# A change to a kernel

A Trainium2 kernel in raw Bass. Each change is traced through the code before it is run; then its result is given, and at the end why.

## The inputs

From the reference program:

~~~python
kernel_name = 'mk_adj_resnorm_d2_adj_r2_2b12ed'
_drawn_inputs = setup_inputs
def setup_inputs(seed: int=0):
    np.random.seed(seed)
    _w = jnp.asarray
    def _rec_inputs():
        import jax
        import jax.numpy as jnp
        _gk = jax.random.key(seed)
        x = -0.000929 + 1 * jax.random.normal(jax.random.fold_in(_gk, 1), (2048, 128), jnp.float32)
        _w = (1.0 + jnp.arange(2048, dtype=jnp.float32)) ** (-0.5)
        _w = _w / _w.mean()
        _pij = jnp.clip(0.000976562 * _w[:, None] * _w[None, :], 0.0, 1.0)
        _a = jax.random.uniform(jax.random.fold_in(_gk, 2), (2048, 2048)) < _pij
        _a = jnp.logical_or(_a, jnp.eye(2048, dtype=bool))
        _af = _a.astype(jnp.float32)
        _af = _af * jax.random.uniform(jax.random.fold_in(_gk, 3), (2048, 2048), jnp.float32, 0.05, 1)
        adj = _af
        return (x, adj)
    x, adj = _rec_inputs()
    def _L0_gnn_setup():
        import jax, jax.numpy as jnp
        import numpy as np
        N = 4096
        D = 128
        key = jax.random.key(seed)
        kx, ka, kw1, kw2 = jax.random.split(key, 4)
        x = jax.random.normal(kx, (N, D), dtype=jnp.float32)
        A = jax.random.uniform(ka, (N, N), dtype=jnp.float32)
        s = 0.05
        W1 = jax.random.normal(kw1, (D, D), dtype=jnp.float32) * s
        b1 = jnp.zeros((D,), dtype=jnp.float32)
        W2 = jax.random.normal(kw2, (D, D), dtype=jnp.float32) * s
        b2 = jnp.zeros((D,), dtype=jnp.float32)
        return {'x': x, 'A': A, 'W1': W1, 'b1': b1, 'W2': W2, 'b2': b2}
    _L0_gnn_all = _L0_gnn_setup()
    _L0_gnn_in = {k: v for k, v in _L0_gnn_all.items() if k in ('W1', 'b1', 'W2', 'b2')}
    del _L0_gnn_all
    def _L1_gnn_setup():
        import jax, jax.numpy as jnp
        import numpy as np
        N = 4096
        F_IN = 128
        FILTERS = 128
        EDGE_PROB = 0.004
        key = jax.random.key(seed)
        k_x, k_a, k_w1, k_w2, k_w3 = jax.random.split(key, 5)
        x = jax.random.normal(k_x, (N, F_IN), dtype=jnp.float32)
        A = (jax.random.uniform(k_a, (N, N)) < EDGE_PROB).astype(jnp.float32)
        scale = 1.0 / np.sqrt(F_IN)
        W1 = jax.random.normal(k_w1, (F_IN, FILTERS), dtype=jnp.float32) * scale
        W2 = jax.random.normal(k_w2, (F_IN, FILTERS), dtype=jnp.float32) * scale
        W3 = jax.random.normal(k_w3, (F_IN, FILTERS), dtype=jnp.float32) * scale
        return {'x': x, 'A': A, 'W1': W1, 'W2': W2, 'W3': W3}
    _L1_gnn_all = _L1_gnn_setup()
    _L1_gnn_in = {k: v for k, v in _L1_gnn_all.items() if k in ('W1', 'W2', 'W3')}
    del _L1_gnn_all
    return {'x': x, 'adj': adj, 'L0_gnn_W1': _L0_gnn_in['W1'], 'L0_gnn_b1': _L0_gnn_in['b1'], 'L0_gnn_W2': _L0_gnn_in['W2'], 'L0_gnn_b2': _L0_gnn_in['b2'], 'L1_gnn_W1': _L1_gnn_in['W1'], 'L1_gnn_W2': _L1_gnn_in['W2'], 'L1_gnn_W3': _L1_gnn_in['W3']}
def setup_inputs(seed=0):
    import zlib
    import numpy as np
    out = dict(_drawn_inputs(seed))
    spreads = {'L0_gnn_b1': (0.0, 0.1), 'L0_gnn_b2': (0.0, 0.1)}
    factors = {}
    for name, (base, spread) in spreads.items():
        noise = np.random.default_rng([zlib.crc32(name.encode()), seed]).standard_normal(out[name].shape)
        drawn = base * np.exp(spread * noise) if base else spread * noise
        out[name] = jnp.asarray(drawn.astype(out[name].dtype))
    for name, factor in factors.items():
        out[name] = (out[name] * factor).astype(out[name].dtype)
    return out
~~~

## The kernel

This version passes the check below. Lines that stand in the diff are not repeated here, as marked.

~~~python
from contextlib import ExitStack
import concourse.bass as bass
from concourse import mybir
P = 128
N = 2048
D = 128
TILES = N // P
CHUNK = 512
CHUNKS = N // CHUNK
TPC = CHUNK // P
GROUPS = 4
STREAMED = TILES // GROUPS - 1
BLOCKS = GROUPS * STREAMED
RING = 4
HOPS = 5
NORMED = (1, 4)
# ... lines 17 to 24 stand in the diff
ACT = mybir.ActivationFunctionType
# ... lines 26 to 44 stand in the diff
        if at in after:
            steps.append(after[at])
    return steps
STEPS = all_steps()
def streamed(k):
    return k % (STREAMED + 1) != STREAMED
# ... lines 51 to 71 stand in the diff
            for n in shape[1:]:
                size *= n
            place[0] += (size + 31) // 32 * 32
            return nc.alloc_sbuf_tensor_at(name, shape, dt, offset=at)
        def psum(name, shape, dt=F32):
            return ctx.enter_context(nc.psum_tensor(name, shape, dt))
# ... lines 78 to 85 stand in the diff
        ring_high = sb("ring_high", [P, RING, CHUNK], F32R)
        ring_low = sb("ring_low", [P, RING, CHUNK], F32R)
        operand_high = sb("operand_high", [P, 2, TILES, D], F32R)
        operand_low = sb("operand_low", [P, 2, TILES, D], F32R)
# ... lines 90 to 98 stand in the diff
        variance = sb("variance", [P, TPC])
        neg_mean = sb("neg_mean", [P, TPC])
        exponent = sb("exponent", [P, TPC])
        rstd = sb("rstd", [P, TPC])
        shift = sb("shift", [P, TPC])
        filters = psum("filters", [P, CHUNKS, CHUNK])
        pair = psum("pair", [P, 2, CHUNK])
        turned = psum("turned", [P, TPC, D])
# ... lines 107 to 121 stand in the diff
        low_used = sem("low_used")
        resident_high_ready = sem("resident_high_ready")
        resident_low_ready = sem("resident_low_ready")
        lift_high_ready = sem("lift_high_ready")
        lift_low_ready = sem("lift_low_ready")
        chunk_summed = sem("chunk_summed")
        chunk_evacuated = sem("chunk_evacuated")
        post_multiplied = sem("post_multiplied")
        operand_high_ready = sem("operand_high_ready")
        operand_low_ready = sem("operand_low_ready")
        residual_added = sem("residual_added")
        stats_ready = sem("stats_ready")
        moments_ready = sem("moments_ready")
        variance_ready = sem("variance_ready")
        exponent_ready = sem("exponent_ready")
# ... lines 137 to 142 stand in the diff
        last_hop_groups = [slice(c * TPC, (c + 1) * TPC) for c in range(CHUNKS - 1)]
        last_hop_groups += [slice(t, t + half_tiles) for t in range(TILES - TPC, TILES, half_tiles)]
        last_banks = [weighted, turned]
        whole_groups = len(NORMED) * CHUNKS - 1
        def sums_of(hop, c):
            if hop in (0, 1, 4):
                return filters[:, c, :]
            if hop == 2:
                return filters[:, 3, :] if c == 2 else pair[:, c % 3, :]
            return pair[:, (c + 1) % 2, :]
        def operands(hop, c):
# ... lines 154 to 195 stand in the diff
        def _(pool):
            nc.gpsimd.memset(ident[:], 0.0).then_inc(ident_zero, 1)
            pool.wait_ge(ident_zero, 1)
            nc.gpsimd.affine_select(out=ident[:], in_=ident[:], compare_op=ALU.not_equal, fill=1.0, base=0,
                                    pattern=[[-1, P]], channel_multiplier=1).then_inc(ident_ready, 1)
            nc.gpsimd.memset(exponent[:], -0.5).then_inc(exponent_ready, 1)
            pool.wait_ge(exponent_ready, 1)
            def root(n, part):
                pool.wait_ge(variance_ready, n + 1)
                nc.gpsimd.tensor_tensor(rstd[:, part], variance[:, part], exponent[:, part], ALU.pow
# ... lines 206 to 233 stand in the diff
                elif hop == 2:
                    pe.wait_ge(residual_added, CHUNKS)
            def post(hop, c):
                pe.wait_ge(chunk_evacuated, hop * CHUNKS + c + 1)
                if (hop, c) == (1, 0):
                    pe.wait_ge(ident_ready, 1)
                elif (hop, c) == (3, 0):
                    pe.wait_ge(layer_1_in, 16)
                elif (hop, c) == (0, 0):
                    pe.wait_ge(layer_0_in, 16)
                bank_free(hop, c)
                for t in range(TPC):
                    tile = chunk_t[:, t * P:(t + 1) * P]
                    if hop in (0, 3):
                        w = V3 if hop else W2
                        last = nc.tensor.matmul(weighted[:, t, :], tile, par[:, w:w + D], start=True, stop=True)
                    else:
                        last = nc.tensor.transpose(turned[:, t, :], tile, ident[:])
                last.then_inc(post_multiplied, 1)
# ... lines 253 to 263 stand in the diff
                    first, last = k == 0 and hop != 4, k == TILES - 1
                if i < STREAMED:
                    a_high, a_low = ring_high[:, n % RING, :], ring_low[:, n % RING, :]
                    pe.wait_ge(high_ready, n + 1)
# ... lines 268 to 281 stand in the diff
                if k == TILES - 1:
                    used.then_inc(chunk_summed, 1)
            pe.wait_ge(warm_ready, 1)
            for _ in range(WARM):
                nc.tensor.matmul(turned[:, 0, :], chunk_t[:, 0:P], chunk_t[:, 0:P], start=True, stop=True)
            n = 0
            for at, (hop, c, k) in enumerate(STEPS):
                for h in range(HOPS):
                    for chunk in range(CHUNKS):
# ... lines 291 to 299 stand in the diff
                elif c == 0 and k % TPC == 0 and k != WIDE:
                    pe.wait_ge(operand_low_ready, operands(hop - 1, k // TPC))
                tile_products(hop, c, k, n)
                n += streamed(k)
            pe.wait_ge(residual_added, residuals(HOPS - 1, CHUNKS - 2))
            for half in range(HALVES):
                pe.wait_ge(chunk_evacuated, HOPS * CHUNKS + half)
                for t in range(half_tiles):
                    k = half * half_tiles + t
                    last = nc.tensor.transpose(last_banks[half][:, t, :], chunk_t[:, k * P:(k + 1) * P], ident[:])
                last.then_inc(post_multiplied, 1)
# ... lines 311 to 333 stand in the diff
                    source = turned[:] if hop == 2 else weighted[:]
# ... lines 335 to 361 stand in the diff
            n = 0
            for hop, c, k in STEPS:
# ... lines 364 to 374 stand in the diff
                        act.wait_ge(high_used, n - RING + 1)
                        act.wait_ge(low_ready, n - RING + 1)
                    if k == WIDE:
                        act.wait_ge(chunk_summed, hop * CHUNKS + c + 1)
                        source = sums_of(hop, c)
                    else:
                        if hop == 0:
                            act.wait_ge(adj_in[c][j * STREAMED + i], 16)
                        source = adj[:, c, j * STREAMED + i, :]
                    nc.scalar.activation(ring_high[:, n % RING, :], source, ACT.Copy).then_inc(high_ready, 1)
                    n += 1
                elif hop == 0:
                    act.wait_ge(resident_in[c][j], 16)
                    nc.scalar.activation(resident_high[:, c, j, :], resident_raw[:, c, j, :], ACT.Copy
                                         ).then_inc(resident_high_ready, 1)
            for n in range(ITEMS, ITEMS + OVERHANG):
                visits(n)
            act.wait_ge(chunk_summed, HOPS * CHUNKS)
            act.wait_ge(post_multiplied, HOPS * CHUNKS - 1)
            for half in range(HALVES):
                part = slice(half * half_tiles * P, (half + 1) * half_tiles * P)
                nc.scalar.activation(chunk_t[:, part], filters[:, CHUNKS - 1, part], ACT.Copy, scale=1.0 / 3.0
                                     ).then_inc(chunk_evacuated, 1)
        @block.vector
        def _(dve):
# ... lines 400 to 418 stand in the diff
                    dve.wait_ge(shift_ready, min(n, whole_groups))
                part = slice(at, at + count)
                nc.vector.tensor_scalar(neg_mean[:, part], moments[:, part, 0], -1.0, None, ALU.mult)
                nc.vector.tensor_scalar(variance[:, part], moments[:, part, 1], EPS, None, ALU.add
                                        ).then_inc(variance_ready, 1)
            def operand_tiles(hop, c):
                part = slice(c * TPC, (c + 1) * TPC)
                dve.wait_ge(operand_high_ready, operands(hop, c))
                high, low = operand_high[:, (hop + 1) % 2, part, :], operand_low[:, (hop + 1) % 2, part, :]
# ... lines 428 to 438 stand in the diff
                        residual(hop, c)
# ... lines 440 to 452 stand in the diff
            n = 0
            for hop, c, k in STEPS:
# ... lines 455 to 466 stand in the diff
                        dve.wait_ge(low_used, n - RING + 1)
                    dve.wait_ge(high_ready, n + 1)
                    source = sums_of(hop, c) if k == WIDE else adj[:, c, j * STREAMED + i, :]
                    nc.vector.tensor_tensor(ring_low[:, n % RING, :], source, ring_high[:, n % RING, :].bitcast(F32),
# ... lines 471 to 477 stand in the diff
            for n in range(ITEMS, ITEMS + OVERHANG):
                visits(n)
            groups = [range(t.start, t.stop) for t in last_hop_groups[-HALVES:]]
            for half, tiles in enumerate(groups):
                part = nodes[:, tiles.start:tiles.stop, :]
                dve.wait_ge(post_multiplied, HOPS * CHUNKS + half)
# ... lines 484 to 499 stand in the diff
    from concourse.bass_utils import run_bass_kernel_spmd
# ... lines 501 to 511 stand in the diff
    ins = [nc.dram_tensor(name, a.shape, F32, kind="ExternalInput").ap() for name, a in arrays.items()]
    out_rows = nc.dram_tensor("out_rows", (P, TILES, D), F32, kind="ExternalOutput").ap()
    graph_layers(nc, *ins, out_rows)
    r = run_bass_kernel_spmd(nc, [arrays], core_ids=[0])
    return np.asarray(r.results[0]["out_rows"]).transpose(1, 0, 2).reshape(N, D)
~~~

## The check

Each version is built for the chip and then run in the instruction-level simulator with its race detector on. The run must end, and the outputs must be finite and agree with the reference within bounds. A version can fail by a data race, a semaphore race, a deadlock, NaN or inf, wrong values, a read of memory that it has not written, or a refusal by the build. The simulator fills memory that was never written with NaN and refuses most reads of bytes that still belong to an earlier tile.

## Change 1, to the kernel above

~~~diff
--- before.py
+++ after.py
@@ -17,8 +17,10 @@
 HALVES = 2
 EPS = 1e-5
 WIDE = TILES
+LIFTS = {0: 0, 2: 1, 3: 2}
 X_GROUPS = ((0, 1), (1, 4), (4, 8), (8, 12), (12, 16))
-WARM = 9
+WARM = 7
+IN_FLIGHT = 16
 F32 = mybir.dt.float32
 F32R = mybir.dt.float32r
 ALU = mybir.AluOpType
@@ -26,19 +28,20 @@
 W2, B1, B2 = 0, D, D + 1
 V3 = B2 + 1
 PARAMS = V3 + D
+AHEAD = {1: 8, 2: 12}
+WIDE_AFTER = {(0, 1): 9, (2, 0): 9, (2, 1): 11}
 def tile_order(hop):
-    if hop != 2:
-        return [(hop, c, k) for c in range(CHUNKS) for k in range(TILES)]
-    early = TILES - TPC
-    order = [(hop, c, k) for c in (0, 1) for k in range(early)]
-    order += [(hop, c, k) for c in (0, 1) for k in range(early, TILES)]
-    return order + [(hop, c, k) for c in (2, 3) for k in range(TILES)]
-def wide_after(hop, c):
-    return {(2, 0): 9, (2, 1): 11}.get((hop, c), 7)
+    last = [(hop, c, k) for c in (2, 3) for k in range(TILES)]
+    if hop == 0:
+        return [(hop, c, g + t) for g in range(0, TILES, TPC) for c in (0, 1) for t in range(TPC)] + last
+    early, ahead = TILES - TPC, AHEAD.get(hop, 0)
+    order = [(hop, 0, k) for k in range(early)] + [(hop, 1, k) for k in range(ahead)]
+    order += [(hop, 0, k) for k in range(early, TILES)] + [(hop, 1, k) for k in range(ahead, TILES)]
+    return order + last
 def all_steps():
     order = [step for hop in range(HOPS) for step in tile_order(hop)]
-    after = {order.index((hop, c, TILES - 1)) + wide_after(hop, c): (hop, c, WIDE)
-             for hop in (2, 3) for c in range(CHUNKS)}
+    after = {order.index((hop, c, TILES - 1)) + WIDE_AFTER.get((hop, c), 7): (hop, c, WIDE)
+             for hop in LIFTS for c in range(CHUNKS)}
     steps = []
     for at, step in enumerate(order):
         steps.append(step)
@@ -51,21 +54,27 @@
 def end_of(hop, c):
     return STEPS.index((hop, c, TILES - 1)) + 1
 def post_step(hop, c):
+    if hop == 0:
+        return STEPS.index((hop, c, WIDE)) + 6
     return end_of(hop, c) + (8 if (hop, c) == (2, 1) else 4)
 BEFORE = [0]
 for _, _, _k in STEPS:
     BEFORE.append(BEFORE[-1] + streamed(_k))
 ITEMS = BEFORE[-1]
-OVERHANG = 8
-def chunk_ends(n):
-    return [(hop, c) for hop in range(HOPS) for c in range(CHUNKS)
-            if (hop, c) != (HOPS - 1, CHUNKS - 1) and BEFORE[end_of(hop, c)] + RING == n]
+APPLIED = 6
+OVERHANG = 12
+LIFT_PARTS = {(0, 2, 0): 1, (1, 2, 0): 2}
+def item_of(hop, c):
+    return BEFORE[STEPS.index((hop, c, WIDE))]
+def evacuations(n):
+    return [(hop, c) for hop in range(HOPS) for c in range(CHUNKS) if (hop, c) != (HOPS - 1, CHUNKS - 1)
+            and (item_of(hop, c) + 1 if hop == 0 else BEFORE[end_of(hop, c)]) + RING == n]
 def posts(n, later):
     return [(hop, c) for hop in range(HOPS) for c in range(CHUNKS)
             if (hop, c) != (HOPS - 1, CHUNKS - 1) and BEFORE[post_step(hop, c)] + RING + later == n]
-def graph_layers(nc: bass.Bass, a_t, lead_in, x_rows, params, lifts, out_rows):
+def graph_layers(nc: bass.Bass, a_t, x_rows, params, lifts, out_rows):
     with ExitStack() as ctx:
-        place = [2048]
+        place = [1152]
         def sb(name, shape, dt=F32):
             at = place[0]
             size = 4
@@ -78,8 +87,6 @@
         def sem(name):
             return ctx.enter_context(nc.semaphore(name))
         adj = sb("adj", [P, CHUNKS, BLOCKS, CHUNK])
-        lead_blocks = range(BLOCKS - 5, BLOCKS)
-        lead = nc.alloc_sbuf_tensor_at("lead", [P, 1 + TILES, D], F32, offset=place[0] - 5 * CHUNK * 4)
         resident_high = sb("resident_high", [P, CHUNKS, GROUPS, CHUNK], F32R)
         resident_raw = nc.alloc_sbuf_tensor_at("resident_raw", [P, CHUNKS, GROUPS, CHUNK], F32, offset=place[0])
         resident_low = sb("resident_low", [P, CHUNKS, GROUPS, CHUNK], F32R)
@@ -90,9 +97,9 @@
         nodes = sb("nodes", [P, TILES, D])
         chunk_t = sb("chunk_t", [P, CHUNK])
         par = sb("par", [P, PARAMS])
-        lift_high = sb("lift_high", [P, 2, D], F32R)
-        lift_raw = nc.alloc_sbuf_tensor_at("lift_raw", [P, 2, D], F32, offset=place[0])
-        lift_low = sb("lift_low", [P, 2, D], F32R)
+        lift_high = sb("lift_high", [P, len(LIFTS), D], F32R)
+        lift_raw = nc.alloc_sbuf_tensor_at("lift_raw", [P, len(LIFTS), D], F32, offset=place[0])
+        lift_low = sb("lift_low", [P, len(LIFTS), D], F32R)
         ident = sb("ident", [P, P])
         stats = sb("stats", [P, TPC, 6])
         moments = sb("moments", [P, TPC, 2])
@@ -107,15 +114,13 @@
         weighted = psum("weighted", [P, TPC, D])
         adj_in = [[sem(f"adj_in{c}_{n}") for n in range(BLOCKS)] for c in range(CHUNKS)]
         resident_in = [[sem(f"resident_in{c}_{j}") for j in range(GROUPS)] for c in range(CHUNKS)]
-        lead_sems = [sem(f"lead_in{g}") for g in range(len(X_GROUPS))]
+        x_in = [sem(f"x_in{g}") for g in range(len(X_GROUPS))]
         layer_0_in = sem("layer_0_in")
-        x_in = sem("x_in")
         lifts_in = sem("lifts_in")
         layer_1_in = sem("layer_1_in")
         warm_ready = sem("warm_ready")
         ident_zero = sem("ident_zero")
         ident_ready = sem("ident_ready")
-        first_multiplied = sem("first_multiplied")
         high_ready = sem("high_ready")
         low_ready = sem("low_ready")
         high_used = sem("high_used")
@@ -137,6 +142,7 @@
         rstd_ready = sem("rstd_ready")
         shift_ready = sem("shift_ready")
         normalised = sem("normalised")
+        last_normalised = sem("last_normalised")
         out_stored = sem("out_stored")
         block = ctx.enter_context(nc.Block())
         half_tiles = TPC // HALVES
@@ -154,42 +160,47 @@
             return len(X_GROUPS) + hop * CHUNKS + c + 1
         def residuals(hop, c):
             return NORMED.index(hop) * CHUNKS + c + 1
-        def x_bank(g):
-            return turned if g % 2 else weighted
+        def residents(c, k):
+            order = tile_order(0)
+            return sum(not streamed(tile) for _, _, tile in order[:order.index((0, c, k)) + 1])
+        def sets(hop):
+            return 1 if hop == 0 else 2
+        def lift_set(n):
+            return slice(0, 1) if n == 1 else slice(1, len(LIFTS))
         @block.sync
         def _(sp):
+            def arrival(c, k):
+                j, i = k // (STREAMED + 1), k % (STREAMED + 1)
+                return adj_in[c][j * STREAMED + i] if i < STREAMED else resident_in[c][j]
             def load(c, k):
                 j, i = k // (STREAMED + 1), k % (STREAMED + 1)
-                if i < STREAMED:
-                    n = j * STREAMED + i
-                    if c == CHUNKS - 1 and n == lead_blocks[0]:
-                        sp.wait_ge(first_multiplied, len(X_GROUPS))
-                    sp.dma_start(adj[:, c, n, :], a_t[c, :, k, :]).then_inc(adj_in[c][n], 16)
-                else:
-                    sp.dma_start(resident_raw[:, c, j, :], a_t[c, :, k, :]).then_inc(resident_in[c][j], 16)
-            def lead_part(g):
-                first, last = X_GROUPS[g]
-                part = slice(first + (g > 0), last + 1)
-                sp.dma_start(lead[:, part, :], lead_in[:, part, :]).then_inc(lead_sems[g], 16)
-            lead_part(0)
-            for k in range(1, TILES):
-                if k == 1:
-                    lead_part(1)
-                elif k % TPC == 2 and k // TPC + 2 < len(X_GROUPS):
-                    lead_part(k // TPC + 2)
-                elif k == TILES - TPC:
+                place = adj[:, c, j * STREAMED + i, :] if i < STREAMED else resident_raw[:, c, j, :]
+                sp.dma_start(place, a_t[c, :, k, :]).then_inc(arrival(c, k), 16)
+            def load_x(g):
+                part = slice(*X_GROUPS[g])
+                sp.dma_start(nodes[:, part, :], x_rows[:, part, :]).then_inc(x_in[g], 16)
+            load_x(0)
+            load_x(1)
+            tiles = [(c, k) for hop, c, k in tile_order(0)]
+            for n, (c, k) in enumerate(tiles):
+                if n == 0:
+                    continue
+                for g, (first, _) in enumerate(X_GROUPS):
+                    if g > 1 and (c, k) == (0, first):
+                        load_x(g)
+                if n >= IN_FLIGHT:
+                    sp.wait_ge(arrival(*tiles[n - IN_FLIGHT]), 16)
+                load(c, k)
+                if n == 24:
+                    sp.dma_start(lift_raw[:, lift_set(1), :], lifts[:, lift_set(1), :]).then_inc(lifts_in, 16)
                     sp.dma_start(par[:, W2:V3], params[:, W2:V3]).then_inc(layer_0_in, 16)
-                load(0, k)
-            for c in range(1, CHUNKS):
-                for k in range(TILES):
-                    if streamed(k):
-                        sp.wait_ge(adj_in[c - 1][k // (STREAMED + 1) * STREAMED + k % (STREAMED + 1)], 16)
-                    load(c, k)
-            sp.dma_start(nodes[:], x_rows[:]).then_inc(x_in, 16)
-            sp.dma_start(lift_raw[:], lifts[:]).then_inc(lifts_in, 16)
+            sp.dma_start(lift_raw[:, lift_set(2), :], lifts[:, lift_set(2), :]).then_inc(lifts_in, 16)
             sp.dma_start(par[:, V3:], params[:, V3:]).then_inc(layer_1_in, 16)
             for n, tiles in enumerate(last_hop_groups):
-                sp.wait_ge(normalised, CHUNKS + n + 1)
+                if n < CHUNKS - 1:
+                    sp.wait_ge(normalised, (CHUNKS + n + 1) * TPC)
+                else:
+                    sp.wait_ge(last_normalised, n - CHUNKS + 2)
                 sp.dma_start(out_rows[:, tiles, :], nodes[:, tiles, :]).then_inc(out_stored, 16)
             sp.wait_ge(out_stored, 16 * len(last_hop_groups))
         @block.gpsimd
@@ -206,28 +217,17 @@
                                         ).then_inc(rstd_ready, 1)
             for n in range(whole_groups):
                 if n:
-                    pool.wait_ge(normalised, n)
+                    pool.wait_ge(normalised, n * TPC)
                 root(n, slice(0, TPC))
                 pool.wait_ge(rstd_ready, n + 1)
                 nc.gpsimd.tensor_tensor(shift[:], neg_mean[:], rstd[:], ALU.mult).then_inc(shift_ready, 1)
-            pool.wait_ge(normalised, whole_groups)
+            pool.wait_ge(normalised, whole_groups * TPC)
             for half in range(HALVES):
                 root(whole_groups + half, slice(half * half_tiles, (half + 1) * half_tiles))
         @block.tensor
         def _(pe):
-            def first_products(g):
-                pe.wait_ge(lead_sems[g], 16)
-                if g >= 2:
-                    pe.wait_ge(operand_low_ready, g - 1)
-                first, last = X_GROUPS[g]
-                for t in range(first, last):
-                    done = nc.tensor.matmul(x_bank(g)[:, t - first, :], lead[:, 1 + t, :], lead[:, 0, :],
-                                            start=True, stop=True)
-                done.then_inc(first_multiplied, 1)
             def bank_free(hop, c):
-                if hop == 0 and c == 0:
-                    pe.wait_ge(operand_low_ready, len(X_GROUPS))
-                elif hop in (0, 2, 3) and c > 0:
+                if hop in (0, 2, 3) and c > 0:
                     pe.wait_ge(operand_low_ready, operands(hop, c - 1))
                 elif hop in NORMED and c > 0:
                     pe.wait_ge(residual_added, residuals(hop, c - 1))
@@ -253,11 +253,11 @@
             def tile_products(hop, c, k, n):
                 j, i = k // (STREAMED + 1), k % (STREAMED + 1)
                 if k == WIDE:
-                    bank = filters[:, c, :]
-                    y_high, y_low = lift_high[:, hop - 2, :], lift_low[:, hop - 2, :]
-                    first, last = hop == 2, False
-                    if (hop, c) == (2, 0):
-                        pe.wait_ge(lift_low_ready, 1)
+                    bank = filters[:, c, :] if hop else pair[:, c % 2, :]
+                    y_high, y_low = lift_high[:, LIFTS[hop], :], lift_low[:, LIFTS[hop], :]
+                    first, last = hop < 3, hop == 0
+                    if c == 0 and hop < 3:
+                        pe.wait_ge(lift_low_ready, sets(hop))
                 else:
                     bank = sums_of(hop, c)
                     y_high, y_low = operand_high[:, hop % 2, k, :], operand_low[:, hop % 2, k, :]
@@ -268,14 +268,14 @@
                 else:
                     a_high, a_low = resident_high[:, c, j, :], resident_low[:, c, j, :]
                     if hop == 0:
-                        pe.wait_ge(resident_high_ready, c * GROUPS + j + 1)
+                        pe.wait_ge(resident_high_ready, residents(c, k))
                 nc.tensor.matmul(bank, y_low, a_high, start=first, stop=False)
                 used = nc.tensor.matmul(bank, y_high, a_high, start=False, stop=False)
                 if i < STREAMED:
                     used.then_inc(high_used, 1)
                     pe.wait_ge(low_ready, n + 1)
                 elif hop == 0:
-                    pe.wait_ge(resident_low_ready, c * GROUPS + j + 1)
+                    pe.wait_ge(resident_low_ready, residents(c, k))
                 used = nc.tensor.matmul(bank, y_high, a_low, start=False, stop=last)
                 if i < STREAMED:
                     used.then_inc(low_used, 1)
@@ -291,9 +291,6 @@
                         if (h, chunk) != (HOPS - 1, CHUNKS - 1) and post_step(h, chunk) == at:
                             post(h, chunk)
                 if hop == 0 and c == 0:
-                    for g, (first, _) in enumerate(X_GROUPS):
-                        if max(first - 2, 0) == k or (first == 1 and k == 0):
-                            first_products(g)
                     for g, (first, _) in enumerate(X_GROUPS):
                         if first == k:
                             pe.wait_ge(operand_low_ready, g + 1)
@@ -311,23 +308,27 @@
         @block.scalar
         def _(act):
             def evacuate(hop, c):
-                act.wait_ge(chunk_summed, hop * CHUNKS + c + 1)
+                if hop == 0:
+                    act.wait_ge(low_used, item_of(hop, c) + 1)
+                else:
+                    act.wait_ge(chunk_summed, hop * CHUNKS + c + 1)
                 if hop or c:
                     act.wait_ge(post_multiplied, hop * CHUNKS + c)
-                sums = sums_of(hop, c)
                 if hop < 2:
                     if (hop, c) == (0, 0):
                         act.wait_ge(layer_0_in, 16)
                     b = B2 if hop else B1
-                    nc.scalar.activation(chunk_t[:], sums, ACT.Relu, bias=par[:, b:b + 1]).then_inc(chunk_evacuated, 1)
+                    source = sums_of(hop, c) if hop else pair[:, c % 2, :]
+                    nc.scalar.activation(chunk_t[:], source, ACT.Relu, bias=par[:, b:b + 1]).then_inc(chunk_evacuated, 1)
                 elif hop < 4:
-                    nc.scalar.activation(chunk_t[:], sums, ACT.Copy).then_inc(chunk_evacuated, 1)
+                    nc.scalar.activation(chunk_t[:], sums_of(hop, c), ACT.Copy).then_inc(chunk_evacuated, 1)
                 else:
-                    nc.scalar.activation(chunk_t[:], sums, ACT.Copy, scale=1.0 / 3.0).then_inc(chunk_evacuated, 1)
+                    nc.scalar.activation(chunk_t[:], sums_of(hop, c), ACT.Copy, scale=1.0 / 3.0
+                                         ).then_inc(chunk_evacuated, 1)
             def operand_tiles(hop, c):
                 part = slice(c * TPC, (c + 1) * TPC)
                 if hop == 1:
-                    act.wait_ge(normalised, c + 1)
+                    act.wait_ge(normalised, (c + 1) * TPC)
                     source = nodes[:, part, :]
                 else:
                     act.wait_ge(post_multiplied, hop * CHUNKS + c + 1)
@@ -335,27 +336,31 @@
                 nc.scalar.activation(operand_high[:, (hop + 1) % 2, part, :], source, ACT.Copy
                                      ).then_inc(operand_high_ready, 1)
             def x_tiles(g):
-                first, last = X_GROUPS[g]
-                act.wait_ge(first_multiplied, g + 1)
-                nc.scalar.activation(operand_high[:, 0, first:last, :], x_bank(g)[:, 0:last - first, :], ACT.Copy
+                part = slice(*X_GROUPS[g])
+                act.wait_ge(x_in[g], 16)
+                nc.scalar.activation(operand_high[:, 0, part, :], nodes[:, part, :], ACT.Copy
                                      ).then_inc(operand_high_ready, 1)
-            def norm_apply(hop, c):
-                act.wait_ge(shift_ready, residuals(hop, c))
-                for t in range(TPC):
-                    tile = nodes[:, c * TPC + t, :]
-                    last = nc.scalar.activation(tile, tile, ACT.Identity, bias=shift[:, t:t + 1],
-                                                scale=rstd[:, t:t + 1])
-                last.then_inc(normalised, 1)
+            def lift_part(n):
+                act.wait_ge(lifts_in, 16 * n)
+                nc.scalar.activation(lift_high[:, lift_set(n), :], lift_raw[:, lift_set(n), :], ACT.Copy
+                                     ).then_inc(lift_high_ready, 1)
+            def norm_apply(hop, c, t):
+                tile = nodes[:, c * TPC + t, :]
+                if t == 0:
+                    act.wait_ge(shift_ready, residuals(hop, c))
+                nc.scalar.activation(tile, tile, ACT.Identity, bias=shift[:, t:t + 1], scale=rstd[:, t:t + 1]
+                                     ).then_inc(normalised, 1)
             def visits(n):
-                for hop, c in chunk_ends(n):
+                for hop, c in evacuations(n):
                     evacuate(hop, c)
                 for hop, c in posts(n, 0):
                     if hop in (0, 2, 3):
                         operand_tiles(hop, c)
-                for hop, c in posts(n, 5):
-                    if hop in NORMED:
-                        norm_apply(hop, c)
-                for hop, c in posts(n, 6):
+                for t in range(TPC):
+                    for hop, c in posts(n, APPLIED + t):
+                        if hop in NORMED:
+                            norm_apply(hop, c, t)
+                for hop, c in posts(n, APPLIED + TPC):
                     if hop == 1:
                         operand_tiles(hop, c)
             act.dma_start(adj[:, 0, 0, :], a_t[0, :, 0, :]).then_inc(adj_in[0][0], 16)
@@ -364,11 +369,10 @@
                 j, i = k // (STREAMED + 1), k % (STREAMED + 1)
                 if hop == 0 and c == 0:
                     for g, (first, _) in enumerate(X_GROUPS):
-                        if max(first - 1, 0) == k:
+                        if first == k:
                             x_tiles(g)
-                if (hop, c, k) == (1, 2, 0):
-                    act.wait_ge(lifts_in, 16)
-                    nc.scalar.activation(lift_high[:], lift_raw[:], ACT.Copy).then_inc(lift_high_ready, 1)
+                if (hop, c, k) in LIFT_PARTS:
+                    lift_part(LIFT_PARTS[hop, c, k])
                 if i < STREAMED:
                     visits(n)
                     if n >= RING:
@@ -400,19 +404,17 @@
             def residual(hop, c):
                 group = nodes[:, c * TPC:(c + 1) * TPC, :]
                 dve.wait_ge(post_multiplied, hop * CHUNKS + c + 1)
-                if (hop, c) == (1, 0):
-                    dve.wait_ge(x_in, 16)
-                elif (hop, c) == (4, 0):
-                    dve.wait_ge(normalised, CHUNKS)
+                if (hop, c) == (4, 0):
+                    dve.wait_ge(normalised, CHUNKS * TPC)
                 nc.vector.tensor_tensor(group, turned[:], group, ALU.add).then_inc(residual_added, 1)
-            def norm_stats(tiles):
+            def norm_stats(tiles, at=0):
                 for t, tile in enumerate(tiles):
-                    last = nc.vector.bn_stats(stats[:, t, :], nodes[:, tile, :])
+                    last = nc.vector.bn_stats(stats[:, at + t, :], nodes[:, tile, :])
                 last.then_inc(stats_ready, 1)
             def norm_moments(n, count, at=0):
-                dve.wait_ge(stats_ready, n + 1)
+                dve.wait_ge(stats_ready, 2 * n + 2 if n < whole_groups else n + whole_groups + 1)
                 for t in range(count):
-                    last = nc.vector.bn_aggr(moments[:, at + t, :], stats[:, t, :])
+                    last = nc.vector.bn_aggr(moments[:, at + t, :], stats[:, at + t, :])
                 last.then_inc(moments_ready, 1)
                 dve.wait_ge(moments_ready, n + 1)
                 if n:
@@ -428,11 +430,16 @@
                 source = {1: nodes[:, part, :], 2: turned[:]}.get(hop, weighted[:])
                 nc.vector.tensor_tensor(low, source, high.bitcast(F32), ALU.subtract).then_inc(operand_low_ready, 1)
             def x_tiles(g):
-                first, last = X_GROUPS[g]
+                part = slice(*X_GROUPS[g])
                 dve.wait_ge(operand_high_ready, g + 1)
-                nc.vector.tensor_tensor(operand_low[:, 0, first:last, :], x_bank(g)[:, 0:last - first, :],
-                                        operand_high[:, 0, first:last, :].bitcast(F32), ALU.subtract
+                nc.vector.tensor_tensor(operand_low[:, 0, part, :], nodes[:, part, :],
+                                        operand_high[:, 0, part, :].bitcast(F32), ALU.subtract
                                         ).then_inc(operand_low_ready, 1)
+            def lift_part(n):
+                dve.wait_ge(lift_high_ready, n)
+                nc.vector.tensor_tensor(lift_low[:, lift_set(n), :], lift_raw[:, lift_set(n), :],
+                                        lift_high[:, lift_set(n), :].bitcast(F32), ALU.subtract
+                                        ).then_inc(lift_low_ready, 1)
             def visits(n):
                 for hop, c in posts(n, 0):
                     if hop in NORMED:
@@ -440,13 +447,16 @@
                 for hop, c in posts(n, 1):
                     if hop in (0, 2, 3):
                         operand_tiles(hop, c)
-                    else:
-                        dve.wait_ge(residual_added, residuals(hop, c))
-                        norm_stats(range(c * TPC, (c + 1) * TPC))
-                for hop, c in posts(n, 2):
+                for half in range(HALVES):
+                    for hop, c in posts(n, 1 + half):
+                        if hop in NORMED:
+                            first = c * TPC + half * half_tiles
+                            dve.wait_ge(residual_added, residuals(hop, c))
+                            norm_stats(range(first, first + half_tiles), half * half_tiles)
+                for hop, c in posts(n, 3):
                     if hop in NORMED:
                         norm_moments(residuals(hop, c) - 1, TPC)
-                for hop, c in posts(n, 7):
+                for hop, c in posts(n, APPLIED + TPC + 1):
                     if hop == 1:
                         operand_tiles(hop, c)
             nc.vector.memset(chunk_t[:, 0:P], 0.0).then_inc(warm_ready, 1)
@@ -455,12 +465,10 @@
                 j, i = k // (STREAMED + 1), k % (STREAMED + 1)
                 if hop == 0 and c == 0:
                     for g, (first, _) in enumerate(X_GROUPS):
-                        if max(first - 1, 0) == k:
+                        if first == k:
                             x_tiles(g)
-                if (hop, c, k) == (1, 2, 0):
-                    dve.wait_ge(lift_high_ready, 1)
-                    nc.vector.tensor_tensor(lift_low[:], lift_raw[:], lift_high[:].bitcast(F32), ALU.subtract
-                                            ).then_inc(lift_low_ready, 1)
+                if (hop, c, k) in LIFT_PARTS:
+                    lift_part(LIFT_PARTS[hop, c, k])
                 if i < STREAMED:
                     visits(n)
                     if n >= RING:
@@ -471,7 +479,7 @@
                                             ALU.subtract).then_inc(low_ready, 1)
                     n += 1
                 elif hop == 0:
-                    dve.wait_ge(resident_high_ready, c * GROUPS + j + 1)
+                    dve.wait_ge(resident_high_ready, residents(c, k))
                     nc.vector.tensor_tensor(resident_low[:, c, j, :], resident_raw[:, c, j, :],
                                             resident_high[:, c, j, :].bitcast(F32), ALU.subtract
                                             ).then_inc(resident_low_ready, 1)
@@ -484,16 +492,15 @@
                 nc.vector.tensor_tensor(part, last_banks[half][:, 0:half_tiles, :], part, ALU.add
                                         ).then_inc(residual_added, 1)
                 dve.wait_ge(residual_added, residuals(HOPS - 1, CHUNKS - 1) + half)
-                norm_stats(tiles)
+                norm_stats(tiles, half * half_tiles)
                 norm_moments(whole_groups + half, half_tiles, half * half_tiles)
-            dve.wait_ge(normalised, whole_groups)
             for half, tiles in enumerate(groups):
                 dve.wait_ge(rstd_ready, whole_groups + half + 1)
                 for t, tile in enumerate(tiles):
                     t += half * half_tiles
                     last = nc.vector.tensor_scalar(nodes[:, tile, :], nodes[:, tile, :], moments[:, t, 0:1],
                                                    rstd[:, t:t + 1], ALU.subtract, ALU.mult)
-                last.then_inc(normalised, 1)
+                last.then_inc(last_normalised, 1)
 def kernel(x, adj, L0_gnn_W1, L0_gnn_b1, L0_gnn_W2, L0_gnn_b2, L1_gnn_W1, L1_gnn_W2, L1_gnn_W3):
     import numpy as np
     import concourse.bacc as bacc
@@ -501,11 +508,10 @@
     x, adj = np.asarray(x), np.asarray(adj)
     arrays = {
         "a_t": adj.reshape(CHUNKS, CHUNK, TILES, P).transpose(0, 3, 2, 1),
-        "lead_in": np.concatenate([np.asarray(L0_gnn_W1)[:, None, :], x.T.reshape(D, TILES, P)], axis=1),
         "x_rows": x.reshape(TILES, P, D).transpose(1, 0, 2),
         "params": np.concatenate([np.asarray(L0_gnn_W2), np.asarray(L0_gnn_b1)[:, None],
                                   np.asarray(L0_gnn_b2)[:, None], np.asarray(L1_gnn_W3)], axis=1),
-        "lifts": np.stack([np.asarray(L1_gnn_W1), np.asarray(L1_gnn_W2)], axis=1),
+        "lifts": np.stack([np.asarray(L0_gnn_W1), np.asarray(L1_gnn_W1), np.asarray(L1_gnn_W2)], axis=1),
     }
     arrays = {name: np.ascontiguousarray(a) for name, a in arrays.items()}
     nc = bacc.Bacc("TRN2", target_bir_lowering=False, num_devices=1, dynamic_dma_scratch_size=1024)
~~~

### Trace

1. The diff in order.
- Constants: `LIFTS`, `IN_FLIGHT = 16`, `WARM` 9 to 7.
- Order: `tile_order` interleaves hops 0 and 1, and WIDE steps are added for hop 0. `post_step`, `evacuations` and `OVERHANG = 12` move visits.
- SBUF: `place = [1152]`, `lead` removed, `lift_*` grow to 3 sets.
- Semaphores: `x_in` is per group, `first_multiplied` is gone, `last_normalised` is added. `lifts_in` now receives two DMAs.
- SP: x goes to `nodes`, with throttled loads and split lift loads.
- Pool: `normalised` counts by TPC.
- PE: the first products are removed, and hop 0 WIDE writes `pair[:, c % 2]`.
- ACT/DVE: `x_tiles` reads `nodes`; `lift_part`, per-tile `norm_apply` and halved `norm_stats` are added.
- Host: `lifts` stacks three matrices.

2. SBUF in bytes: 1152 + adj 98304 = 99456; residents 65536 → 164992; rings 16384 → 181376; operands 32768 → 214144; nodes 8192 → 222336; chunk_t 2048 → 224384; par 1032 padded to 1056 → 225440; lifts 2 × 1536 → 228512; ident 512 → 229024; stats 96, moments 32 and five 32-byte tensors → 229312. The Trainium skill gives 224 KiB = 229376 active bytes. It fits by 64. The start 1152 lies above `dynamic_dma_scratch_size=1024`; what else the builder places there is not printed.

3. Step positions. Order indices for hop 0: (0,0,15)=27, (0,1,15)=31, (0,2,15)=47, (0,3,15)=63. WIDE follows indices 34, 40, 54, 70, so it stands at STEPS 35, 42, 57, 74. Posts are at 41, 48, 63, 80. Hop 1 starts at order 64, step 67.

4. Is the new hop 0 algebra right? The sums are [D_in, 512] in `filters[:, c, :]`. WIDE uses `lift_high[:, 0, :]` (W1) as stationary, giving W1.T @ sums in `pair`. `ACT.Relu` then takes B1 and the post multiplies by W2. `LIFTS` indices 0, 1, 2 match `np.stack([L0 W1, L1 W1, L1 W2])`. `first, last = hop < 3, hop == 0` starts afresh in hops 0 and 2 and accumulates in hop 3, as the filter sum needs. This closes.

5. Banks in hop 0. `pair[0]` is written at step 57 after its step 35 use. Between them post(0,0) at 41 waits `chunk_evacuated` 1, so the ACT read is over. `pair[1]`: 42, post 48, then 74. Hop 1 starts `filters[0]` at step 67; its DVE read ended before PE passed `low_ready` at step 35. `filters[1]` is the same through step 42, and `filters[3]` through step 74. ACT reads a WIDE source before DVE, which waits `high_ready`. `weighted` is rewritten at 48 only after `operand_low_ready` 6. No conflict.

6. Can hop 0 evacuation deadlock? Evacuation (0,0) comes at item_of+5 and needs `low_used` item_of+1; PE has used that slot's high part already and its low part depends on DVE at an earlier item. BEFORE[41] is item_of+4. Evacuation (0,1) needs post 41, which precedes WIDE 42. Evacuation (0,3) needs post 63, before 74. All advance.

7. Operands for hop 1. Tiles 0, 4, 8, 12 of c=0 stand at steps 67, 71, 76, 88. The last needs post 80; DVE makes it at BEFORE[80]+5, needing `low_used` BEFORE[80]+1. Steps 80 to 87 are (1,1,0..7), with six streamed items, so it arrives. c=1 uses tiles below 8 before step 88 and higher ones after. Closed.

8. Hop 1 normalisation. Let N=BEFORE[96], the post of (1,0); post(1,1) at 104 is N+6. ACT applies (1,0) at N+10..N+13 and forms operands at N+14; (1,1) applies at N+16. DVE moments of (1,1) come at N+13 and wait only `shift_ready` 1. Post(1,3) is N+30, so its low operands come at N+45, needing `low_used` N+41; PE needs them at step 156 with N+45 used. No cycle.

9. Counts. `stats_ready` is 2 per whole group: 14 after seven, then 15 and 16, matching `n + whole_groups + 1` for n=7, 8. `normalised` reaches 28; SP waits 20, 24, 28, then `last_normalised` 1 and 2. Pool waits 28 before the last roots, so the removed DVE wait leaves no open access to `rstd`. The last (4,2) apply is at ITEMS-9+4+9 = ITEMS+4, inside the overhang.

10. `nodes`: ACT waits `x_in[g]`, DVE waits `operand_high_ready`, and the residual comes later on DVE. The removed wait in `residual` is covered. `residents(c, k)` counts hop 0 order on ACT, DVE and PE alike. SP waits only on arrivals; tile 0 comes from ACT's own DMA, so the throttle cannot lock.

11. `lifts_in`. SP after n == 24: `sp.dma_start(lift_raw[:, lift_set(1), :], ...).then_inc(lifts_in, 16)`. After the loop: the same for `lift_set(2)`, again `.then_inc(lifts_in, 16)`. ACT at (0,2,0): `act.wait_ge(lifts_in, 16 * n)` with n=1, so 16; at (1,2,0) it is 32. Can the second DMA feed the wait for 16? The total is 32, so 16 is an intermediate value.

12. Is the second DMA held until the first landed? Between them SP waits `arrival(*tiles[n - IN_FLIGHT])` up to tile 47 at n=63. Those are adjacency semaphores, each of its own DMA; none is `lifts_in`. Under "DMA: Bandwidth & Descriptors" completion is not FIFO per issuing engine, and two DMAs in flight on one semaphore can pass a lower wait before the earlier one has landed. A later adjacency arrival therefore does not prove that the first lift load landed.

13. Is it held until ACT's wait? No SP wait from n=24 to the second lift load depends on ACT past its initial DMA. Nothing orders the second increments after `wait_ge(lifts_in, 16)`. In likely timing ACT reaches (0,2,0), the 33rd tile, before SP reaches the end, but that is timing, not order. Every other input load with a wait has its own semaphore; `out_stored` is shared but waited on only at its total.

14. Weighing. Space, banks, counts and progress close. The one open item is the wait for 16 on `lifts_in`, which increments of both lift DMAs can meet. Data order of `lift_raw` set 0 rests on the same wait, so a data race would be the secondary form. The forecast is a semaphore race; the doubt is whether the detector treats the loads of one queue as ordered.

Verdict before the run: it fails with a semaphore race (chance of passing: 42 in 100).

### Result

The version passed the check. It also gave the right result on a Trainium2 chip.

## Why change 1 passed

A near version deadlocked:

~~~text
DeadlockException: Deadlock detected!
simulate(): machine quiescent with 15 timeline(s) still parked — deadlock:
  Core 0: ACT waits for PE, PE waits for ACT.
  Core 0: ACT is stuck at I-1987 (EventSemaphore, just before kernel.py:385): high_used (Sem177) is 6 and must be >= 7. PE I-308 (Matmult, kernel.py:270) would add 1, but comes 5 instructions after I-301, where PE is stuck; 245 more instructions would add to it.
  Core 0: PE is stuck at I-301 (Matmult, kernel.py:269): resident_high_ready (Sem179) is 3 and must be >= 5. ACT I-1994 (Activation, kernel.py:389) would add 1, but comes 4 instructions after I-1987, where ACT is stuck; 12 more instructions would add to it.
[cut]
~~~

From that version to this one (the hunks that bear on the fault; 2 others are left out):

~~~diff
--- before.py
+++ after.py
@@ -161,4 +161,7 @@
         def residuals(hop, c):
             return NORMED.index(hop) * CHUNKS + c + 1
+        def residents(c, k):
+            order = tile_order(0)
+            return sum(not streamed(tile) for _, _, tile in order[:order.index((0, c, k)) + 1])
         def sets(hop):
             return 1 if hop == 0 else 2
@@ -266,5 +269,5 @@
                     a_high, a_low = resident_high[:, c, j, :], resident_low[:, c, j, :]
                     if hop == 0:
-                        pe.wait_ge(resident_high_ready, c * GROUPS + j + 1)
+                        pe.wait_ge(resident_high_ready, residents(c, k))
                 nc.tensor.matmul(bank, y_low, a_high, start=first, stop=False)
                 used = nc.tensor.matmul(bank, y_high, a_high, start=False, stop=False)
@@ -273,5 +276,5 @@
                     pe.wait_ge(low_ready, n + 1)
                 elif hop == 0:
-                    pe.wait_ge(resident_low_ready, c * GROUPS + j + 1)
+                    pe.wait_ge(resident_low_ready, residents(c, k))
                 used = nc.tensor.matmul(bank, y_high, a_low, start=False, stop=last)
                 if i < STREAMED:
@@ -477,5 +480,5 @@
                     n += 1
                 elif hop == 0:
-                    dve.wait_ge(resident_high_ready, c * GROUPS + j + 1)
+                    dve.wait_ge(resident_high_ready, residents(c, k))
                     nc.vector.tensor_tensor(resident_low[:, c, j, :], resident_raw[:, c, j, :],
                                             resident_high[:, c, j, :].bitcast(F32), ALU.subtract
~~~

The easiest place to break was the count on `resident_high_ready` and `resident_low_ready`. `tile_order(0)` now interleaves chunks 0 and 1, so residents are made in the order (0,0,3), (0,1,3), (0,0,7), (0,1,7). `residents(c, k)` counts in that order: (0,1,3) waits for 2.

The near version kept `c * GROUPS + j + 1`, which asks 5 there. Its message fits. ACT has made three residents and stands at item 10, tile (0,1,5), needing `high_used` >= 10 - 4 + 1 = 7. PE has used six items, tiles 0 to 2 of both chunks, and waits for 5. ACT's next resident, (0,1,7), comes after its blocked wait, so neither moves. The deciding rule comes from the code: a cumulative threshold must follow the producer's issue order. The message confirms it.

The shared `lifts_in` is also ordered. SP issues the second lift load only after full arrivals of tiles queued behind the first. All these loads span 128 partitions, so k = 16, and the Trainium skill's DMA page says a semaphore write lands after every earlier write of its SDMA engine. The first load's 16 is complete before the second starts.

The trace in hindsight. The forecast was wrong. Step 12 failed: "a later adjacency arrival therefore does not prove that the first lift load landed". It took the page's warning about a later k = 1 DMA and an earlier k = 16 DMA without working out k. Here both have a leading dimension of 128. `sp.wait_ge(arrival(*tiles[n - IN_FLIGHT]), 16)` waits at n = 41 for tile 25, issued after the lift load, on all 16 engines. Strongly ordered writes then place the lift data and its increments earlier. Step 14 inherits the error when it says that increments of both lift DMAs can meet the wait: ACT's wait for 16 can be met only by the first load. Steps 11 and 13 state true facts, that 16 is below the total of 32 and that nothing orders the second load after ACT's wait, but no order back from ACT is needed. How the detector models this is not shown; likely it accepts the same order.

Step 10 closed the real risk in one clause, that `residents(c, k)` counts alike on ACT, DVE and PE, without running the interleaved numbers.

To carry over. When a loop order is interleaved, recompute every cumulative semaphore threshold in the producer's new order. Before calling a shared DMA semaphore racy, work out k for each load and see whether a full wait on a later load of the same queue over the same engines separates them.
